# A change to a kernel

A Trainium2 kernel in Tile. Each change is traced through the code before it is run; then its result is given, and at the end why.

## The reference

~~~python
import numpy as np
import jax
import jax.numpy as jnp
def _softmax(x, axis=-1):
    return jax.nn.softmax(x, axis=axis)
def _gelu(x):
    return jax.nn.gelu(x, approximate=True)
def _silu(x):
    return jax.nn.silu(x)
def _sigmoid(x):
    return jax.nn.sigmoid(x)
def _layernorm(x, axis=-1, eps=1e-5):
    m = jnp.mean(x, axis=axis, keepdims=True)
    v = jnp.var(x, axis=axis, keepdims=True)
    return (x - m) / jnp.sqrt(v + eps)
def _scatter_add(tgt, idx, src, axis=0):
    return tgt.at[idx].add(src)
def _segment_sum(src, seg, n):
    return jax.ops.segment_sum(src, seg, n)
kernel_name = 'mk_adj_preln_d2_adj_512_650f68'
def setup_inputs(seed: int = 0):
    np.random.seed(seed)
    _w = jnp.asarray
    def _rec_inputs():
        import jax
        import jax.numpy as jnp
        _gk = jax.random.key(seed)
        x = -0.0005207 + 1.001 * jax.random.normal(jax.random.fold_in(_gk, 1), (2708, 512), jnp.float32)
        _w = (1.0 + jnp.arange(2708, dtype=jnp.float32)) ** -0.5
        _w = _w / _w.mean()
        _pij = jnp.clip(0.00590842 * _w[:, None] * _w[None, :], 0.0, 1.0)
        _a = jax.random.uniform(jax.random.fold_in(_gk, 2), (2708, 2708)) < _pij
        _af = _a.astype(jnp.float32)
        adj = _af
        return x, adj
    x, adj = _rec_inputs()
    def _L0_gnn_setup():
        import jax, jax.numpy as jnp
        import numpy as np
        NEG_INF = -10000000000.0
        LEAKY_ALPHA = 0.2
        key = jax.random.key(seed)
        k1, k2, k3, k4, k5 = jax.random.split(key, 5)
        N, F, H, D = (4096, 512, 8, 64)
        X = jax.random.normal(k1, (N, F), dtype=jnp.float32)
        A = jax.random.randint(k2, (N, N), 0, 2).astype(jnp.float32)
        W = jax.random.normal(k3, (H, F, D), dtype=jnp.float32) * (1.0 / np.sqrt(F))
        b = jnp.zeros((H, D), dtype=jnp.float32)
        a_self = jax.random.normal(k4, (H, D), dtype=jnp.float32) * (1.0 / np.sqrt(D))
        a_neigh = jax.random.normal(k5, (H, D), dtype=jnp.float32) * (1.0 / np.sqrt(D))
        return {'X': X, 'A': A, 'W': W, 'b': b, 'a_self': a_self, 'a_neigh': a_neigh}
    _L0_gnn_all = _L0_gnn_setup()
    _L0_gnn_in = {k: v for k, v in _L0_gnn_all.items() if k in ('W', 'b', 'a_self', 'a_neigh', )}
    del _L0_gnn_all
    def _L1_gnn_setup():
        import jax, jax.numpy as jnp
        import numpy as np
        N, D_IN, D_ATTN, STEPS, P_NUC, TAU = (4096, 512, 64, 2, 0.9, 1.0)
        LN_EPS = 1e-05
        def _xavier(key, shape):
            fan_in, fan_out = (shape[-2], shape[-1])
            lim = np.sqrt(6.0 / (fan_in + fan_out))
            return jax.random.uniform(key, shape, jnp.float32, -lim, lim)
        def _adj_from_feats(Xa, W1, W2, W3):
            Q = Xa @ W1
            K = Xa @ W3
            logits = Q @ W2 @ K.T / TAU
            idx = jnp.argsort(-logits, axis=1)
            vals = jnp.take_along_axis(logits, idx, axis=1)
            csum = jnp.cumsum(jax.nn.softmax(vals, axis=1), axis=1)
            k_i = jnp.sum(csum < P_NUC, axis=1) + 1
            ranks = jnp.arange(logits.shape[1])[None, :]
            keep_sorted = ranks < k_i[:, None]
            inv = jnp.argsort(idx, axis=1)
            keep = jnp.take_along_axis(keep_sorted, inv, axis=1)
            masked = jnp.where(keep, logits, -jnp.inf)
            return jax.nn.softmax(masked, axis=1)
        key = jax.random.key(seed)
        ks = jax.random.split(key, 9)
        return {'X': jax.random.normal(ks[0], (N, D_IN), jnp.float32), 'S': jax.random.uniform(ks[1], (N, N), jnp.float32), 'W1': _xavier(ks[2], (D_IN, D_ATTN)), 'W2': _xavier(ks[3], (D_ATTN, D_ATTN)), 'W3': _xavier(ks[4], (D_IN, D_ATTN)), 'U1': _xavier(ks[5], (STEPS, D_IN, D_IN)), 'U2': _xavier(ks[6], (STEPS, D_IN, D_IN)), 'U3': _xavier(ks[7], (STEPS, D_IN, D_IN)), 'gamma': jnp.ones((D_IN,), jnp.float32), 'beta': jnp.zeros((D_IN,), jnp.float32)}
    _L1_gnn_all = _L1_gnn_setup()
    _L1_gnn_in = {k: v for k, v in _L1_gnn_all.items() if k in ('W1', 'W2', 'W3', 'U1', 'U2', 'U3', 'gamma', 'beta', )}
    del _L1_gnn_all
    return {
        "x": x,
        "adj": adj,
        "L0_gnn_W": _L0_gnn_in["W"],
        "L0_gnn_b": _L0_gnn_in["b"],
        "L0_gnn_a_self": _L0_gnn_in["a_self"],
        "L0_gnn_a_neigh": _L0_gnn_in["a_neigh"],
        "L1_gnn_W1": _L1_gnn_in["W1"],
        "L1_gnn_W2": _L1_gnn_in["W2"],
        "L1_gnn_W3": _L1_gnn_in["W3"],
        "L1_gnn_U1": _L1_gnn_in["U1"],
        "L1_gnn_U2": _L1_gnn_in["U2"],
        "L1_gnn_U3": _L1_gnn_in["U3"],
        "L1_gnn_gamma": _L1_gnn_in["gamma"],
        "L1_gnn_beta": _L1_gnn_in["beta"],
    }
def reference(x, adj, L0_gnn_W, L0_gnn_b, L0_gnn_a_self, L0_gnn_a_neigh, L1_gnn_W1, L1_gnn_W2, L1_gnn_W3, L1_gnn_U1, L1_gnn_U2, L1_gnn_U3, L1_gnn_gamma, L1_gnn_beta):
    import jax
    import jax.numpy as jnp
    def _L0_gnn_ref(X, A, W, b, a_self, a_neigh):
        import jax, jax.numpy as jnp
        import numpy as np
        NEG_INF = -10000000000.0
        LEAKY_ALPHA = 0.2
        feats = jnp.einsum('nf,hfd->hnd', X, W)
        e_self = jnp.einsum('hnd,hd->hn', feats, a_self)
        e_neigh = jnp.einsum('hnd,hd->hn', feats, a_neigh)
        dense = e_self[:, :, None] + e_neigh[:, None, :]
        dense = jnp.where(dense >= 0, dense, LEAKY_ALPHA * dense)
        mask = NEG_INF * (1.0 - A)
        dense = dense + mask[None, :, :]
        attn = jax.nn.softmax(dense, axis=-1)
        out = jnp.einsum('hnm,hmd->hnd', attn, feats) + b[:, None, :]
        H, N, D = out.shape
        out = jnp.transpose(out, (1, 0, 2)).reshape(N, H * D)
        return jax.nn.relu(out)
    def _L1_gnn_ref(X, S, W1, W2, W3, U1, U2, U3, gamma, beta):
        import jax, jax.numpy as jnp
        import numpy as np
        N, D_IN, D_ATTN, STEPS, P_NUC, TAU = (4096, 512, 64, 2, 0.9, 1.0)
        LN_EPS = 1e-05
        def _xavier(key, shape):
            fan_in, fan_out = (shape[-2], shape[-1])
            lim = np.sqrt(6.0 / (fan_in + fan_out))
            return jax.random.uniform(key, shape, jnp.float32, -lim, lim)
        def _adj_from_feats(Xa, W1, W2, W3):
            Q = Xa @ W1
            K = Xa @ W3
            logits = Q @ W2 @ K.T / TAU
            idx = jnp.argsort(-logits, axis=1)
            vals = jnp.take_along_axis(logits, idx, axis=1)
            csum = jnp.cumsum(jax.nn.softmax(vals, axis=1), axis=1)
            k_i = jnp.sum(csum < P_NUC, axis=1) + 1
            ranks = jnp.arange(logits.shape[1])[None, :]
            keep_sorted = ranks < k_i[:, None]
            inv = jnp.argsort(idx, axis=1)
            keep = jnp.take_along_axis(keep_sorted, inv, axis=1)
            masked = jnp.where(keep, logits, -jnp.inf)
            return jax.nn.softmax(masked, axis=1)
        n = X.shape[0]
        S = S + jnp.eye(n, dtype=X.dtype)
        Rf = S / jnp.clip(S.sum(axis=1, keepdims=True), 1e-12)
        Rb = S / jnp.clip(S.sum(axis=0), 1e-12)[:, None]
        Xf, Xb, Xa = (X, X, X)
        Z = jnp.zeros_like(X)
        for s in range(STEPS):
            A = _adj_from_feats(Xa, W1, W2, W3)
            Xf = Rf @ Xf
            Xb = Rb @ Xb
            Xa = A @ Xa
            Z = Z + (Xf @ U1[s] + Xb @ U2[s] + Xa @ U3[s])
        Y = X + Z
        mu = Y.mean(axis=-1, keepdims=True)
        var = Y.var(axis=-1, keepdims=True)
        return (Y - mu) / jnp.sqrt(var + LN_EPS) * gamma + beta
    h = jnp.maximum(_layernorm(x, axis=-1), 0.0)
    x = x + _L0_gnn_ref(h, adj, L0_gnn_W, L0_gnn_b, L0_gnn_a_self, L0_gnn_a_neigh)
    h = jnp.maximum(_layernorm(x, axis=-1), 0.0)
    x = x + _L1_gnn_ref(h, adj, L1_gnn_W1, L1_gnn_W2, L1_gnn_W3, L1_gnn_U1, L1_gnn_U2, L1_gnn_U3, L1_gnn_gamma, L1_gnn_beta)
    return x
~~~

## The kernel

This version passes the check below. Parts that the changes do not touch are left out, as marked.

~~~python
import math
from contextlib import ExitStack
import concourse.bass as bass
import concourse.tile as tile
from concourse import mybir
from concourse.masks import make_identity
from concourse._compat import with_exitstack
F32 = mybir.dt.float32
BF16 = mybir.dt.bfloat16
I32 = mybir.dt.int32
U8 = mybir.dt.uint8
F32R = mybir.dt.float32r
AF = mybir.ActivationFunctionType
OP = mybir.AluOpType
AX = mybir.AxisListType
PSUM = bass.MemoryType.PSUM
# ... lines 17 to 21 left out
P = 128
LEAKY_ALPHA = 0.2
# ... lines 24 to 29 left out
ABOUT = (0.88, 1.0, 1.12)
# ... lines 31 to 58 left out
):
    nc = tc.nc
    N, D = x.shape
    H, _, DH = w_gat.shape
    DA = w1.shape[1]
    STEPS = u1.shape[0]
    assert D == H * DH == 512 and STEPS == 2 and DA == 64
    KD = D // P
    NT = -(-N // P)
    rows = [min(P, N - i * P) for i in range(NT)]
    cols = [slice(i * P, i * P + rows[i]) for i in range(NT)]
# ... lines 70 to 73 left out
    TG = 4
    tgroups = [list(range(g, min(g + TG, NT))) for g in range(0, NT, TG)]
    G = 2
    pairs = [list(range(g, min(g + G, NT))) for g in range(0, NT, G)]
    quads = [list(range(g, min(g + 2 * G, NT))) for g in range(0, NT, 2 * G)]
    dram = ctx.enter_context(tc.tile_pool(name="dram", bufs=1, space=DRAM))
    const = ctx.enter_context(tc.tile_pool(name="const", bufs=1))
# ... lines 81 to 90 left out
    en_d = dram.tile([H, N], F32, name="en_d")
    rank_d = dram.tile([NT * P], BF16, name="rank_d")
    ident = const.tile([P, P], F32, name="ident")
# ... lines 94 to 103 left out
    def moments(pool, src, pr):
        st = pool.tile([P, 6], F32, name="ln_st")
        mv = pool.tile([P, 2], F32, name="ln_mv")
        rs = pool.tile([P, 1], F32, name="ln_rs")
        nc.vector.bn_stats(st[:pr], src)
        nc.vector.bn_aggr(mv[:pr], st[:pr])
        nc.gpsimd.tensor_scalar(rs[:pr], mv[:pr, 1:2], LN_EPS, None, op0=OP.add)
        nc.gpsimd.tensor_tensor(rs[:pr], rs[:pr], nhalf[:pr], OP.pow)
        return mv[:pr, 0:1], rs[:pr]
    def transposed(pool, psum, src, pr, name):
        pt = psum.tile([P, KD, P], F32, name="t")
        for k in range(KD):
            nc.tensor.transpose(pt[:, k, :pr], src[:pr, k * P:(k + 1) * P], ident[:pr, :pr])
        dst = pool.tile([P, KD, P], F32, name=name)
        nc.scalar.copy(dst[:, :, :pr], pt[:, :, :pr])
        return dst
    kw = const.tile([P, KD, 2 * DA], F32, name="kw")
    def project(pool, pk, v_t, t, s):
        pr = rows[t]
        for k in range(KD):
            nc.tensor.matmul(pk[:, :pr], lhsT=kw[:, k, :], rhs=v_t[:, k, :pr], start=(k == 0), stop=(k == KD - 1))
        big = pool.tile([P, P], F32, name="kq_b")
        hl = pool.tile([P, 2, P], F32, name="kq_hl")
        if pr < P:
            nc.gpsimd.memset(hl, 0.0)
        nc.scalar.copy(hl[:, 1, :pr], pk[:, :pr])
        nc.scalar.mul(big[:, :pr], pk[:, :pr], 4097.0)
        high, x = hl[:, 0, :pr], hl[:, 1, :pr]
        nc.gpsimd.tensor_tensor(high, big[:, :pr], x, op=OP.subtract)
        nc.gpsimd.tensor_tensor(high, big[:, :pr], high, op=OP.subtract)
        nc.gpsimd.tensor_tensor(x, x, high, op=OP.subtract)
        nc.gpsimd.dma_start(out=kq_d[s][:, :, t * P:(t + 1) * P], in_=hl)
    def split_rows(pool, eng, x, t, to):
        pr = rows[t]
# ... lines 138 to 141 left out
        eng.tensor_tensor(hl[:pr, 1], x, hl[:pr, 0], op=OP.subtract)
        nc.gpsimd.dma_start(out=to[t * P:(t + 1) * P], in_=hl)
    C = 1.0 - LEAKY_ALPHA
    DV = DH + 1
    HG = 4
    hgroups = [list(range(g, min(g + HG, H))) for g in range(0, H, HG)]
    NB = -(-NT // TG)
    tchunks = []
    for c in range(NB):
        t0 = tchunks[-1][-1] + 1 if c else 0
        tchunks.append(list(range(t0, t0 + NT // NB + (c < NT % NB))))
    with ExitStack() as l0:
        big = l0.enter_context(tc.tile_pool(name="l0", bufs=1))
        fw = big.tile([P, NT, H, DV], F32, name="fw")
        kk = big.tile([P, NT, H], F32, name="kk")
        b_b = big.tile([P, D], F32, name="b_b")
        fsum = big.tile([P, D], F32, name="fsum")
        lone = big.tile([P, NT], F32, name="lone")
        lone_n = big.tile([P, NT], F32, name="lone_n")
        cpart = big.tile([P, NT, len(tchunks)], F32, name="cpart")
        nc.sync.dma_start(out=b_b, in_=row_bcast(b_gat, D))
        beta_b = big.tile([P, D], F32, name="beta_b")
# ... lines 164 to 169 stand in the diff
                    out=w_sb[:, k, :].rearrange("p (h d) -> p h d", h=H),
                    in_=w_gat[:, k * P:(k + 1) * P, :].rearrange("h p d -> p h d"),
                )
            wa = wp.tile([P, KD, 2 * H], F32, name="wa")
            for i, vec in enumerate((a_self, a_neigh)):
                v_b = pp.tile([P, D], F32, name="v_b")
                nc.sync.dma_start(out=v_b, in_=row_bcast(vec, D))
                for k in range(KD):
                    prod = pp.tile([P, D], F32, name="prod")
                    nc.vector.tensor_mul(prod, w_sb[:, k, :], v_b)
                    nc.vector.tensor_reduce(wa[:, k, i * H:(i + 1) * H],
                                            prod.rearrange("p (h d) -> p h d", h=H),
                                            axis=AX.X, op=OP.add)
            nc.sync.dma_start(out=kw[:, :, :DA], in_=w3.rearrange("(k p) a -> p k a", p=P))
            w1_sb = wp.tile([P, KD, DA], F32, name="w1_sb")
            w2_sb = wp.tile([DA, DA], F32, name="w2_sb")
            w1_t = wp.tile([DA, KD, P], F32, name="w1_t")
            nc.sync.dma_start(out=w1_sb, in_=w1.rearrange("(k p) a -> p k a", p=P))
            nc.sync.dma_start(out=w2_sb, in_=w2)
            pw_t = ps.tile([P, KD, P], F32, name="tp")[:DA]
            for k in range(KD):
                nc.tensor.transpose(pw_t[:, k], w1_sb[:, k], ident)
            nc.scalar.copy(w1_t, pw_t)
            pw = ps.tile([P, D], F32, name="pf")[:, :KD * DA].rearrange("p (k a) -> p k a", k=KD)
            for k in range(KD):
# ... lines 195 to 235 stand in the diff
            for k in range(KD):
                hsum_b = pp.tile([P, P], F32, name="hsum_b")
                nc.vector.tensor_copy(hsum_b, hsum[:, k:k + 1].to_broadcast([P, P]))
                nc.tensor.matmul(psum_f, lhsT=hsum_b, rhs=w_sb[:, k, :],
                                 start=(k == 0), stop=(k == KD - 1))
            nc.scalar.copy(fsum, psum_f)
        adjp = l0.enter_context(tc.tile_pool(name="l0adj", bufs=2))
        rbp = l0.enter_context(tc.tile_pool(name="l0r", bufs=2))
        tp = l0.enter_context(tc.tile_pool(name="l0t", bufs=10))
        work = l0.enter_context(tc.tile_pool(name="l0work", bufs=2))
        small = l0.enter_context(tc.tile_pool(name="l0small", bufs=3))
        halves = l0.enter_context(tc.tile_pool(name="l0halves", bufs=1))
        ps_o = l0.enter_context(tc.tile_pool(name="l0pso", bufs=6, space=PSUM))
        ps_t = l0.enter_context(tc.tile_pool(name="l0pst", bufs=1, space=PSUM))
        def row_sums(t):
            pr = rows[t]
            arow = adjp.tile([P, N], F32, name="arow", bufs=1)
            nc.sync.dma_start(out=arow[:pr], in_=adj[cols[t], :])
            nc.scalar.activation(arow[:pr], arow[:pr], AF.Copy, accum_out=rsum[:pr, t:t + 1])
            nc.gpsimd.tensor_scalar(lone[:pr, t:t + 1], rsum[:pr, t:t + 1], 0.0, None, op0=OP.is_equal)
            nc.gpsimd.tensor_scalar(lone_n[:pr, t:t + 1], lone[:pr, t:t + 1], float(N), None, op0=OP.mult)
        def shares(grp, n0, cw):
            r_b = rbp.tile([P, HG, 512], F32, name="r_b")
            nc.sync.dma_start(
                out=r_b[:, :len(grp), :cw],
# ... lines 261 to 283 stand in the diff
                    nc.vector.tensor_scalar(den[:pr, grp[0]:grp[-1] + 1], pn[:pr, :, DH],
                                            lone_n[:pr, t:t + 1], None, op0=OP.add)
                nc.vector.reciprocal(rden[:pr], den[:pr])
                for pn, grp in zip(pns, hgroups):
                    s = slice(grp[0], grp[-1] + 1)
                    nc.vector.scalar_tensor_tensor(o3[:pr, s, :], f3[:pr, s, :], lone[:pr, t:t + 1],
                                                   pn[:pr, :, :DH], op0=OP.mult, op1=OP.add)
                nc.gpsimd.tensor_mul(o3[:pr], o3[:pr], rden[:pr].unsqueeze(2).to_broadcast([pr, H, DH]))
                nc.gpsimd.tensor_add(o[:pr], o[:pr], b_b[:pr])
            def normed():
                xt, o = held
                nc.vector.scalar_tensor_tensor(o[:pr], o[:pr], 0.0, xt[:pr], op0=OP.max, op1=OP.add)
                held.extend(moments(small, o[:pr], pr))
                nc.gpsimd.tensor_add(xt[:pr], o[:pr], beta_b[:pr])
# ... lines 298 to 317 stand in the diff
            n0, n1 = tiles[0] * P, min((tiles[-1] + 1) * P, N)
            cw = n1 - n0
            r_bs = [shares(grp, n0, cw) for grp in hgroups[:1]]
            a_c = []
            for t in range(NT):
                pr = rows[t]
                a_c.append(adjp.tile([P, 512], F32, name="a_c", bufs=NT + 2))
                nc.sync.dma_start(out=a_c[t][:pr, :cw], in_=adj_t[cols[t], n0:n1])
# ... lines 326 to 329 left out
                nc.scalar.activation(s_c[:pr, :cw], a_c[t][:pr, :cw], AF.Copy,
                                     accum_out=cpart[:pr, t, ci:ci + 1])
                if t in tiles:
                    d = slice(t * P - n0, t * P - n0 + pr)
                    nc.gpsimd.tensor_tensor(s_c[:pr, d], s_c[:pr, d].bitcast(F32), ident[:pr, :pr], op=OP.add)
                nc.sync.dma_start(out=s_d[t * P:(t + 1) * P, n0:n0 + wide], in_=s_c[:, :wide].bitcast(F32))
            for t in tiles:
                row_sums(t)
# ... lines 338 to 344 stand in the diff
                        e = tp.tile([P, 512], F32, name="e")
                        nc.vector.scalar_tensor_tensor(e[:pr, :cw], r_b[:pr, i, :cw], kk[:pr, t, hd:hd + 1],
                                                       a_c[t][:pr, :cw], op0=OP.max, op1=OP.mult)
                        nc.tensor.matmul(po[i][:, :cw], lhsT=fw[:pr, t, hd, :], rhs=e[:pr, :cw],
                                         start=(t == 0), stop=(t == NT - 1))
                    for stage in later.pop(t, ()):
# ... lines 351 to 359 stand in the diff
        if NFULL:
            nc.vector.tensor_reduce(csum[:, :NFULL], cpart[:, :NFULL, :], axis=AX.X, op=OP.add)
        if NFULL < NT:
            nc.vector.tensor_reduce(csum[:rows[-1], NFULL:], cpart[:rows[-1], NFULL:, :], axis=AX.X, op=OP.add)
    for r, c0, c1 in [(P, 0, NFULL), (rows[-1], NFULL, NT)]:
        if c0 == c1:
            continue
        s = (slice(0, r), slice(c0, c1))
# ... lines 368 to 381 left out
    NA = len(ABOUT)
    down = const.tile([P, 1], F32, name="down")
    below_d = const.tile([P, P], BF16, name="below_d")
    with tc.tile_pool(name="ramps", bufs=1) as pool:
# ... lines 386 to 389 left out
        nc.vector.scalar_tensor_tensor(ones, across, 1.0, ident, op0=OP.mult, op1=OP.mult, accum_out=down)
        nc.vector.tensor_scalar(below_d, across, down, None, op0=OP.is_lt)
    class Logits:
# ... lines 393 to 395 left out
        def queries(self):
            _, small, _ = self.pools
            self.q = []
            for t in self.grp:
# ... lines 400 to 403 left out
                self.q.append(q)
        def products(self):
            wide, small, ps_l = self.pools
            for q, t in zip(self.q, self.grp):
                pr = rows[t]
                p = wide.tile([P, N], F32, name="p", bufs=4)
                for c0, c1 in chunks:
                    pl = ps_l.tile([P, 512], F32, name="t")
                    for i in range(2):
                        nc.tensor.matmul(pl[:, :c1 - c0], lhsT=q[:, i], rhs=self.keys[:, c0:c1],
                                         start=(i == 0), stop=(i == 1))
                    nc.scalar.copy(p[:pr, c0:c1], pl[:pr, :c1 - c0])
                self.p.append(p)
        def exp(self, looks=True):
            _, small, _ = self.pools
# ... lines 419 to 421 left out
            self.half = small.tile([P, G], F32, name="half")
            self.pts = small.tile([P, NA, 3, G], F32, name="pts")
            self.th = small.tile([P, NA, G], F32, name="th_a")
            self.thr, self.top, self.cap = (small.tile([P, G], F32, name=n) for n in ("thr", "top", "cap"))
            self.nth = small.tile([P, NA, G], F32, name="nth", bufs=1)
            self.above = small.tile([P, NA, G], F32, name="above", bufs=1)
            self.signs = small.tile([P, NA, G], F32, name="signs", bufs=1)
# ... lines 429 to 477 left out
    def search(lg, looked, early, late):
        (wide, small, _), grp, ps_, tot, thr, s = lg.pools, lg.grp, lg.p, lg.tot, lg.thr, lg.s
# ... lines 480 to 484 left out
        keep = [wide.tile([P, N], F32, name="keep") for _ in tiles]
# ... lines 486 to 572 left out
        left = vec("left")
# ... lines 574 to 614 left out
        def bisect():
# ... lines 616 to 631 left out
            half = junk.shape[1]
# ... lines 633 to 648 left out
        def finish(go):
# ... lines 650 to 708 left out
            v.tensor_tensor(over, den, cut, op=OP.subtract)
# ... lines 710 to 712 left out
        def branch(go):
# ... lines 714 to 728 left out
            for arm in tc.Switch({DVE: what}, (1 << G) + 1):
                if 0 < arm < 1 << G:
                    ties([x for x in tiles if arm >> x[0] & 1])
                elif arm == 1 << G and go == 0:
# ... lines 733 to 735 left out
                elif arm == 1 << G and go == 1:
# ... lines 737 to 739 left out
                elif arm == 1 << G:
# ... lines 741 to 743 left out
        rden = small.tile([P, G], F32, name="rden1")
        v.reciprocal(rden, den)
        return keep, rden
    for s in range(STEPS):
        last = s == STEPS - 1
        with ExitStack() as st:
            big = st.enter_context(tc.tile_pool(name=f"s{s}big", bufs=1))
            wide = st.enter_context(tc.tile_pool(name=f"s{s}wide", bufs=2))
            sp = st.enter_context(tc.tile_pool(name=f"s{s}sp", bufs=4 if last else 3))
            work = st.enter_context(tc.tile_pool(name=f"s{s}work", bufs=2))
            up = st.enter_context(tc.tile_pool(name=f"s{s}u", bufs=4))
            parts = None if last else st.enter_context(tc.tile_pool(name=f"s{s}parts", bufs=2))
            small = st.enter_context(tc.tile_pool(name=f"s{s}small", bufs=2))
            ps_t = st.enter_context(tc.tile_pool(name=f"s{s}pst", bufs=2, space=PSUM))
            ps_a = st.enter_context(tc.tile_pool(name=f"s{s}psa", bufs=2, space=PSUM))
            ps_s = st.enter_context(tc.tile_pool(name=f"s{s}pss", bufs=1, space=PSUM))
            va = big.tile([P, NT, D], F32, name="va")
            keys = big.tile([P, N], F32R, name="keys")
            h = (NT - NT % G - G) * P
            for c in (slice(0, h), slice(h, N)):
                for i in range(2):
                    nc.sync.dma_start(out=keys[i * DA:(i + 1) * DA, c].bitcast(F32), in_=kq_d[s][:DA, i, c])
            rank = big.tile([P, N], BF16, name="rank") if last else None
            def values():
                for t in range(NT):
                    nc.sync.dma_start(out=va[:rows[t], t, :], in_=(xa_d if last else va_d)[cols[t], :])
            if last:
                g_b = big.tile([P, D], F32, name="g_b")
                nc.sync.dma_start(out=g_b, in_=row_bcast(gamma, D))
            def part(half, b):
                if b // 2 >= len(quads):
                    return []
# ... lines 776 to 787 stand in the diff
                    nc.sync.dma_start(out=s_r[:, :w].bitcast(F32),
                                      in_=s_d[c * P:(c + 1) * P, quad[0] * P:quad[0] * P + w])
                    for j in range(len(quad)):
                        for h in range(2):
                            nc.tensor.matmul(half[j], lhsT=s_r[:, j * P:(j + 1) * P], rhs=hl[:, h],
                                             start=(c == 0 and h == 0), stop=(c == NT - 1 and h == 1))
                def scaled(t, ps, i, inv, to):
                    pr = rows[t]
                    x = work.tile([P, D], F32, name="xe")
                    nc.scalar.activation(x[:pr], ps[:pr], AF.Copy, scale=inv[:pr, t:t + 1])
                    nc.gpsimd.dma_start(out=xfb_d[i, cols[t], :], in_=x[:pr])
                    if not last:
                        split_rows(parts, nc.vector, x[:pr], t, to)
                steps += [lambda c=c: product(c) for c in cs]
                if last or not first:
                    for j, t in enumerate(quad):
                        if first or not last:
                            steps.append(lambda j=j, t=t: scaled(t, half[j], 0, rinv, fhl_d))
                        if not first:
                            steps.append(lambda j=j, t=t: scaled(t, half[j], 1, cinv, bhl_d))
                return steps
            def paced(steps, n):
                for step in steps[:n]:
                    step()
                del steps[:n]
            def diffused(grp):
                out_ = []
                for i in range(2):
                    for t in grp:
                        x = work.tile([P, D], F32, name=f"x{i}")
                        nc.sync.dma_start(out=x[:rows[t]], in_=xfb_d[i, cols[t], :])
                        out_.append(x)
                return out_[:len(grp)], out_[len(grp):]
            def attended(grp, keep, rden, fills, others, then):
                def turned(i, t, cs):
                    pr = rows[t]
                    pt = ps_t.tile([P, TG, P], F32, name="t")
                    at = work.tile([P, TG, P], F32, name="at")
                    for j, c in enumerate(cs):
                        nc.tensor.transpose(pt[:rows[c], j, :pr], keep[i][:pr, cols[c]], ident[:pr, :pr])
                    full = sum(rows[c] == P for c in cs)
                    for r, j0, j1 in ((P, 0, full), (rows[cs[-1]], full, len(cs))):
                        if j0 < j1:
                            nc.scalar.copy(at[:r, j0:j1, :pr], pt[:r, j0:j1, :pr])
                    return at
                steps = [(i, t, cs) for i, t in enumerate(grp) for cs in tgroups]
                at = turned(*steps[0])
                xa = []
                total = len(others)
                for n, (i, t, cs) in enumerate(steps):
                    pr = rows[t]
                    nxt = turned(*steps[n + 1]) if n + 1 < len(steps) else then()
                    if n >= 3:
                        paced(fills, 1 + i if last else 1 if n > 8 else 2)
                    if cs[0] == 0:
                        pa = ps_a.tile([P, D], F32, name="a")
                    for j, c in enumerate(cs):
                        nc.tensor.matmul(pa[:pr], lhsT=at[:rows[c], j, :pr], rhs=va[:rows[c], c, :],
                                         start=(c == 0), stop=(c == NT - 1))
                    if not last:
                        paced(others, 1 + i)
                    elif i or len(grp) == 1:
                        paced(others, (total + 10) // 13)
                    if cs[-1] == NT - 1:
                        xa.append(work.tile([P, D], F32, name="xa"))
                        nc.scalar.activation(xa[i][:pr], pa[:pr], AF.Copy, scale=rden[:pr, i:i + 1])
                        if not last:
                            nc.gpsimd.dma_start(out=xa_d[cols[t], :], in_=xa[i][:pr])
                    at = nxt
                return xa, at
            def turned_rows(grp, v):
                return [transposed(up, ps_t, v[i], rows[t], "v_t") for i, t in enumerate(grp)]
            def mixed(grp, v_t, xb, xa, others, fills):
                pz = [ps_a.tile([P, D], F32, name="a") for _ in grp]
                for n, u in enumerate((u1, u2, u3)):
                    nxt = turned_rows(grp, (xb, xa)[n]) if n < 2 else None
                    for k in range(KD):
                        u_k = up.tile([P, D], F32, name="u_k", bufs=4 if last else 3)
                        nc.sync.dma_start(out=u_k, in_=u[s, k * P:(k + 1) * P, :])
                        for i, t in enumerate(grp):
                            nc.tensor.matmul(pz[i][:rows[t]], lhsT=v_t[i][:, k, :rows[t]], rhs=u_k,
                                             start=(n == 0 and k == 0), stop=(n == 2 and k == KD - 1))
                        paced(others, 1)
                        if n < 2 and k < 3:
                            paced(fills, 1)
                    if n == 2 and not last:
                        for i, t in enumerate(grp):
                            project(small, ps_t.tile([P, 512], F32, name="t"), v_t[i], t, s + 1)
                    v_t = nxt
                out_ = []
                for i, t in enumerate(grp):
                    pr = rows[t]
                    y = work.tile([P, D], F32, name="yo")
                    nc.scalar.copy(y[:pr], pz[i][:pr])
                    z = work.tile([P, D], F32, name="xw", bufs=2) if last else va[:, t, :]
                    if last:
                        nc.sync.dma_start(out=z[:pr], in_=y_d[cols[t], :])
                    nc.gpsimd.tensor_tensor(y[:pr], y[:pr], z[:pr], op=OP.add)
                    if not last:
                        nc.gpsimd.dma_start(out=y_d[cols[t], :], in_=y[:pr])
                    out_.append((t, y))
                return out_
            def normed(t, y):
                pr = rows[t]
                mean, rs = moments(small, y[:pr], pr)
                xb = work.tile([P, D], F32, name="xw", bufs=2)
                nc.sync.dma_start(out=xb[:pr], in_=xb_d[cols[t], :])
                def rest():
                    nc.vector.scalar_tensor_tensor(y[:pr], y[:pr], mean, g_b[:pr], op0=OP.subtract, op1=OP.mult)
                    nc.vector.scalar_tensor_tensor(y[:pr], y[:pr], rs, xb[:pr], op0=OP.mult, op1=OP.add)
                    nc.gpsimd.dma_start(out=out[cols[t], :], in_=y[:pr])
                return rest
            def ranks():
                same = wide.tile([P, N], F32, name="keep")
                mask = wide.tile([P, N], F32, name="keep").bitcast(BF16)[:, :(NT + 1) * P]
                junk = wide.tile([P, -(-N // 4) * 2], F32, name="junk", bufs=1).bitcast(BF16)[:, :N]
# ... lines 904 to 909 left out
                for c0, c1 in chunks:
                    pl = ps_t.tile([P, 512], F32, name="t")
                    nc.tensor.matmul(pl[:, :c1 - c0], lhsT=ramp, rhs=keys[:, c0:c1], start=True, stop=True)
                    nc.scalar.copy(same[:, c0:c1], pl[:, :c1 - c0])
                for cs in tgroups:
                    pt = ps_t.tile([P, TG, P], F32, name="t")
                    for j, c in enumerate(cs):
                        nc.tensor.transpose(pt[:rows[c], j], same[:, cols[c]], ident)
                    full = [c for c in cs if rows[c] == P]
                    for r, c0, c1 in ((P, cs[0], cs[0] + len(full)), (rows[cs[-1]], cs[0] + len(full), cs[-1] + 1)):
                        if c0 < c1:
                            nc.scalar.copy(own[:r, c0:c1], pt[:r, c0 - cs[0]:c1 - cs[0], 0])
                def counted(ts):
                    for t in ts:
                        pr = rows[t]
# ... lines 925 to 929 left out
                def spread():
                    pt = ps_t.tile([P, TG, P], F32, name="t")
                    nc.tensor.transpose(pt[:NT, 0], rk, ident)
                    rk_t = small.tile([NT, P], BF16, name="rk_t", bufs=1)
                    nc.scalar.copy(rk_t, pt[:NT, 0])
                    nc.sync.dma_start(out=rank_d.rearrange("(t p) -> t p", p=P), in_=rk_t)
                    nc.sync.dma_start(out=rank, in_=row_bcast(rank_d, N))
# ... lines 937 to 939 left out
            pools = (wide, small, ps_t)
            NP = len(pairs)
            with tc.manual_schedule(engines={PE, ACT, DVE, SP}):
                counted, spread = ranks() if last else (None, None)
                lg = [Logits(pools, s, grp, keys, rank) for grp in pairs[:1]]
                lg[0].queries()
                lg[0].products()
                steps = lg[0].exp(looks=False)
                if last:
                    counted()
                for step in steps:
                    step()
                half = []
                lg += [Logits(pools, s, grp, keys, rank) for grp in pairs[1:2]]
                lg[1].queries()
                for step in part(half, 0):
                    step()
# ... lines 957 to 972 stand in the diff
                        return lambda: [rest() for rest in norms]
                    def late(g=g):
                        if g >= 0:
                            keep, rden = ready
# ... lines 977 to 988 stand in the diff
                        for rest in norms:
                            rest()
                        late()
                if last:
                    for rest in [normed(t, y) for t, y in done]:
                        rest()
# ... lines 995 to 998 left out
def kernel(**inputs):
# ... lines 1000 to 1006 left out
    for name in _INS:
# ... lines 1008 to 1010 left out
        args.append(nc.dram_tensor(f"in_{name}_dram", a.shape, _mybir.dt.from_np(a.dtype), kind="ExternalInput").ap())
    for i, (shape, dtype) in enumerate(_OUTS):
        dt = _mybir.dt.from_np(_np.dtype(dtype))
        args.append(nc.dram_tensor(f"out_{i}_dram", shape, dt, kind="ExternalOutput").ap())
# ... lines 1015 to 1019 left out
~~~

## The check

Each version is built for the chip and then run in the instruction-level simulator with its race detector on. The run must end, and the outputs must be finite and agree with the reference within bounds. A version can fail by a data race, a semaphore race, a deadlock, NaN or inf, wrong values, a read of memory that it has not written, or a refusal by the build. The simulator fills memory that was never written with NaN and refuses most reads of bytes that still belong to an earlier tile. Tile gives a tile its slot at its first write; tiles of one tag take their slots in the order in which the code first writes them, while other ready work may be reordered; a deadlock over slots is found when the kernel is built.

## Change 1, to the kernel above

~~~diff
--- before.py
+++ after.py
@@ -164,6 +164,16 @@
         nc.sync.dma_start(out=beta_b, in_=row_bcast(beta, D))
         with tc.tile_pool(name="l0w", bufs=1) as wp, tc.tile_pool(name="l0p", bufs=2) as pp, \
                 tc.tile_pool(name="l0ps", bufs=2, space=PSUM) as ps:
+            def cleared(t):
+                pr = rows[t]
+                xt = pp.tile([P, D], F32, name="xt", bufs=3)
+                nc.sync.dma_start(out=xt[:pr], in_=x[cols[t], :])
+                h = pp.tile([P, D], F32, name="h", bufs=3)
+                mean, rs = moments(pp, xt[:pr], pr)
+                nc.vector.tensor_scalar(h[:pr], xt[:pr], mean, rs, op0=OP.subtract, op1=OP.mult)
+                nc.gpsimd.tensor_scalar(h[:pr], h[:pr], 0.0, None, op0=OP.max)
+                return h
+            hts = [cleared(t) for t in range(min(2, NT))]
             w_sb = wp.tile([P, KD, D], F32, name="w_sb")
             for k in range(KD):
                 nc.sync.dma_start(
@@ -195,41 +205,44 @@
                 nc.tensor.matmul(pw[:, k], lhsT=w1_t[:, k], rhs=w2_sb, start=True, stop=True)
             nc.scalar.copy(kw[:, :, DA:], pw)
             hs = wp.tile([P, KD, NT], F32, name="hs")
-            r_t = wp.tile([H, N], F32, name="r_t")
             for t in range(NT):
                 pr = rows[t]
-                xt = pp.tile([P, D], F32, name="xt", bufs=3)
-                nc.sync.dma_start(out=xt[:pr], in_=x[cols[t], :])
-                h = pp.tile([P, D], F32, name="h")
-                mean, rs = moments(pp, xt[:pr], pr)
-                nc.vector.tensor_scalar(h[:pr], xt[:pr], mean, rs, op0=OP.subtract, op1=OP.mult)
-                nc.gpsimd.tensor_scalar(h[:pr], h[:pr], 0.0, None, op0=OP.max)
+                h = hts[t]
                 pt = ps.tile([P, KD, P], F32, name="tp")
                 h_t = pp.tile([P, KD, P], F32, name="h_t")
                 for k in range(KD):
                     nc.tensor.transpose(pt[:, k, :pr], h[:pr, k * P:(k + 1) * P], ident[:pr, :pr])
+                if t + 2 < NT:
+                    hts.append(cleared(t + 2))
                 for k in range(KD):
                     nc.scalar.activation(h_t[:, k, :pr], pt[:, k, :pr], AF.Copy,
                                          accum_out=hs[:, k, t:t + 1])
                 pf = ps.tile([P, D], F32, name="pf")
-                pe = ps.tile([P, H], F32, name="pe")
-                pr_t = ps.tile([H, P], F32, name="pr_t")
-                for k in range(KD):
-                    nc.tensor.matmul(pe[:pr], lhsT=h_t[:, k, :pr], rhs=wa[:, k, H:],
-                                     start=(k == 0), stop=(k == KD - 1))
-                for k in range(KD):
-                    nc.tensor.matmul(pr_t[:, :pr], lhsT=wa[:, k, :H], rhs=h_t[:, k, :pr],
-                                     start=(k == 0), stop=(k == KD - 1))
+                pe = ps.tile([P, 2 * H], F32, name="pe")
                 for k in range(KD):
                     nc.tensor.matmul(pf[:pr], lhsT=h_t[:, k, :pr], rhs=w_sb[:, k, :],
                                      start=(k == 0), stop=(k == KD - 1))
-                nc.scalar.activation(fw[:pr, t, :, DH], pe[:pr], AF.Exp)
-                nc.scalar.activation(kk[:pr, t, :], pe[:pr], AF.Exp, scale=-C)
-                nc.scalar.activation(r_t[:, cols[t]], pr_t[:, :pr], AF.Exp, scale=C)
+                for k in range(KD):
+                    nc.tensor.matmul(pe[:pr], lhsT=h_t[:, k, :pr], rhs=wa[:, k, :],
+                                     start=(k == 0), stop=(k == KD - 1))
+                nc.scalar.activation(fw[:pr, t, :, DH], pe[:pr, H:], AF.Exp)
+                nc.scalar.activation(kk[:pr, t, :], pe[:pr, H:], AF.Exp, scale=-C)
+                if t % TG == 0:
+                    es = pp.tile([P, TG, H], F32, name="es")
+                    if t + TG > NT or rows[min(t + TG, NT) - 1] < P:
+                        nc.gpsimd.memset(es, 0.0)
+                nc.scalar.copy(es[:pr, t % TG, :], pe[:pr, :H])
+                if t % TG == TG - 1 or t == NT - 1:
+                    pr_t = ps.tile([TG * H, P], F32, name="pr_t")
+                    nc.tensor.transpose(pr_t, es.rearrange("p t h -> p (t h)"), ident)
+                    r_t = pp.tile([TG * H, P], F32, name="r_t")
+                    nc.scalar.activation(r_t, pr_t, AF.Exp, scale=C)
+                    for j in range(t % TG + 1):
+                        c = t - t % TG + j
+                        nc.sync.dma_start(out=en_d[:, cols[c]], in_=r_t[j * H:(j + 1) * H, :rows[c]])
                 nc.vector.tensor_mul(fw[:pr, t, :, :DH],
                                      pf[:pr].rearrange("p (h d) -> p h d", h=H),
                                      fw[:pr, t, :, DH:].to_broadcast([pr, H, DH]))
-            nc.sync.dma_start(out=en_d, in_=r_t)
             hsum = wp.tile([P, KD], F32, name="hsum")
             nc.vector.tensor_reduce(hsum, hs, axis=AX.X, op=OP.add)
             psum_f = ps.tile([P, D], F32, name="pf")
@@ -261,23 +274,23 @@
                 in_=bass.AP(tensor=en_d.tensor, offset=en_d.offset + grp[0] * N + n0,
                             ap=[[0, P], [N, len(grp)], [1, cw]]))
             return r_b
-        def finished(t, o_t, c0):
+        def finished(t, o_t, c0, bank):
             pr = rows[t]
             f3 = fsum.rearrange("p (h d) -> p h d", h=H)
             pns, held = [], []
             def turned():
-                xt = work.tile([P, D], F32, name="xt0")
+                xt = work.tile([P, D], F32, name="xt0", bufs=3)
                 nc.sync.dma_start(out=xt[:pr], in_=x[cols[t], :])
                 held.append(xt)
                 for g, grp in enumerate(hgroups):
-                    pn = ps_t.tile([P, 512], F32, name=f"pn{g}")
+                    pn = bank(g)
                     pns.append(pn[:, :HG * DV].rearrange("p (h d) -> p h d", h=HG))
                     for i, hd in enumerate(grp):
                         nc.tensor.transpose(pns[g][:pr, i, :], o_t[:, hd, c0:c0 + pr], ident[:DV, :DV])
             def shared():
                 den = small.tile([P, H], F32, name="den")
                 rden = small.tile([P, H], F32, name="rden")
-                o = work.tile([P, D], F32, name="o")
+                o = work.tile([P, D], F32, name="o", bufs=3)
                 held.append(o)
                 o3 = o.rearrange("p (h d) -> p h d", h=H)
                 for pn, grp in zip(pns, hgroups):
@@ -298,20 +311,20 @@
                 nc.gpsimd.dma_start(out=xb_d[cols[t], :], in_=xt[:pr])
             def cleared():
                 _, o, mean, rs = held
-                v = work.tile([P, D], F32, name="v")
+                v = work.tile([P, D], F32, name="v", bufs=3)
                 held.append(v)
                 nc.vector.tensor_scalar(o[:pr], o[:pr], mean, rs, op0=OP.subtract, op1=OP.mult)
                 nc.scalar.activation(v[:pr], o[:pr], AF.Relu)
                 nc.gpsimd.dma_start(out=va_d[cols[t], :], in_=v[:pr])
             def asked():
                 v = held[4]
-                pt = ps_t.tile([P, 512], F32, name="pn0").rearrange("p (k d) -> p k d", k=KD)
+                pt = bank(0).rearrange("p (k d) -> p k d", k=KD)
                 for k in range(KD):
                     nc.tensor.transpose(pt[:, k, :pr], v[:pr, k * P:(k + 1) * P], ident[:pr, :pr])
-                v_t = work.tile([P, KD, P], F32, name="v_t", bufs=1)
+                v_t = work.tile([P, KD, P], F32, name="v_t", bufs=2)
                 nc.scalar.copy(v_t[:, :, :pr], pt[:, :, :pr])
                 split_rows(halves, nc.gpsimd, v[:pr], t, vhl_d)
-                project(halves, ps_t.tile([P, 512], F32, name="pn1"), v_t, t, 0)
+                project(halves, bank(1), v_t, t, 0)
             return [turned, shared, normed, cleared, asked]
         later = {}
         for ci, tiles in enumerate(tchunks):
@@ -338,7 +351,7 @@
             r_bs += [shares(grp, n0, cw) for grp in hgroups[1:]]
             o_t = work.tile([DV, H, 512], F32, name="o_t", bufs=1)
             for grp, r_b in zip(hgroups, r_bs):
-                po = [ps_o.tile([DV, 512], F32, name="po") for _ in grp]
+                po = [ps_o.tile([P, 512], F32, name="po")[:DV] for _ in grp]
                 for t in range(NT):
                     pr = rows[t]
                     for i, hd in enumerate(grp):
@@ -351,9 +364,14 @@
                         stage()
                 for i, hd in enumerate(grp):
                     nc.scalar.copy(o_t[:, hd, :cw], po[i][:, :cw])
+            final = ci == len(tchunks) - 1
             for i, t in enumerate(tiles):
-                for n, stage in enumerate(finished(t, o_t, t * P - n0)):
-                    later.setdefault(i * 5 + n, []).append(stage)
+                if final:
+                    bank = lambda g: ps_o.tile([P, 512], F32, name="po")
+                else:
+                    bank = lambda g: ps_t.tile([P, 512], F32, name=f"pn{g}")
+                for n, stage in enumerate(finished(t, o_t, t * P - n0, bank)):
+                    later.setdefault(n if final else i * 5 + n, []).append(stage)
         for n in sorted(later):
             for stage in later[n]:
                 stage()
@@ -776,12 +794,12 @@
                 quad = quads[b // 2]
                 first = b % 2 == 0
                 w = len(quad) * P
-                if last or first:
-                    half[:] = [ps_s.tile([P, D], F32, name=f"q{i}") for i in range(len(quad))]
                 hl_d = (fhl_d if first else bhl_d) if last else vhl_d
                 cs = range(NT) if last else range(0, NT // 2) if first else range(NT // 2, NT)
                 steps = []
                 def product(c):
+                    if c == 0:
+                        half[:] = [ps_s.tile([P, D], F32, name=f"q{i}") for i in range(len(quad))]
                     hl = sp.tile([P, 2, D], F32R, name="hl", bufs=3)
                     nc.sync.dma_start(out=hl.bitcast(F32), in_=hl_d[c * P:(c + 1) * P])
                     s_r = sp.tile([P, 2 * G * P], F32R, name="s_r")
@@ -957,16 +975,19 @@
                 values()
                 done = []
                 ready = None
+                looks, left = [], []
                 for g in range(-1, NP):
                     fills = []
                     if g + 2 < NP:
                         lg[g + 2].products()
+                    paced(looks, len(looks))
                     if g + 3 < NP:
                         lg.append(Logits(pools, s, pairs[g + 3], keys, rank))
                         lg[g + 3].queries()
                     norms = [normed(t, y) for t, y in done] if last else []
                     done = []
-                    others = part(half, g + 2)
+                    others = left + part(half, g + 2)
+                    left = []
                     def early(g=g):
                         if g + 2 < NP:
                             fills.extend(lg[g + 2].exp())
@@ -977,12 +998,15 @@
                             xf, xb = diffused(pairs[g])
                             xa, v_t = attended(pairs[g], keep, rden, fills, others, lambda: turned_rows(pairs[g], xf))
                             done.extend(mixed(pairs[g], v_t, xb, xa, others, fills))
-                        elif last:
+                            paced(others, len(others))
+                            paced(fills, len(fills))
+                            return
+                        if last:
                             spread()
-                        if g < 0:
-                            paced(fills, len(fills))
-                        paced(others, len(others))
-                        paced(fills, len(fills))
+                        paced(fills, 5 + G * NA)
+                        paced(others, NT if last else NT - NT // 2)
+                        looks.extend(fills)
+                        left.extend(others)
                     if g + 1 < NP:
                         ready = search(lg[g + 1], g >= 0, early, late)
                     else:
~~~

### Trace

1. The hunks, in order:
   - l0 setup: `cleared(t)` is issued two tiles ahead; `h` goes to `bufs=3`.
   - Projection: `pe` becomes `[P, 2*H]`; new `es`, `pr_t` `[TG*H, P]` and per-group `r_t`; `en_d` is written per tile.
   - `finished` takes `bank`; `xt0`, `o`, `v` go to `bufs=3`, `v_t` to 2.
   - `po` is allocated as `[P, 512]` and sliced to `[:DV]`.
   - The last chunk runs its stages level by level, on `po` banks.
   - `part` allocates `half` inside `product(c)` at `c == 0`.
   - The main loop gains `looks` and `left`, which carry steps from one trip to the next, and `late` is restructured.

2. Setup prefetch. N = 2708 gives NT = 22, with `rows[21]` = 20. `hts` starts with tiles 0 and 1. Trip t transposes `hts[t]` and then calls `cleared(t + 2)`. At t = 0 slots 0, 1 and 2 are held. At t = 1 the fourth `h` takes tile 0's slot, whose transposes are already written. Trip 19 issues tile 21, and trips 20 and 21 issue none. The order of first writes has no cycle.

3. Are all of `es` and `pr_t` defined? Groups 0-3 through 16-19 fill all four columns with 128 rows. At t = 20, `t + TG` = 24 > 22, so the memset runs first and tiles 20 and 21 overwrite part of it. The transpose takes [128, 32] with the 128-wide identity and gives [32, 128]. `r_t[j*H:(j+1)*H, :rows[c]]` goes to `en_d[:, cols[c]]`, 20 columns for c = 21, so every column of `en_d` is written. Columns `:H` of `wa` are `a_self`, as the old `pr_t` used, and `H:` are `a_neigh`, as the old `pe` used. GpSimd touches only SBUF here, and ScalarE reads PSUM legally.

4. PSUM in setup: `tp`, `pf`, `pe` and `pr_t`, two each, make 8 banks. In l0: 6 `po` plus `pn0` and `pn1` make 8. `pf` and `pe` are in different banks, so a start flag in one does not clear the other; the Trainium skill's PSUM page makes the cleared region one bank. This closes.

5. Does the last chunk run out of slots? NB = 6, and the chunk sizes are 4, 4, 4, 4, 3, 3, so the last holds 19, 20, 21. Three `turned` calls take six `po` banks after the last `nc.scalar.copy(o_t...)` has released them. Three `shared` calls then read them all. The seventh `po` comes in `asked`, later. `xt0`, `o` and `v` hold three tiles each with three slots, and `small` has `bufs=3` for `den`, `ln_mv` and `ln_rs`. No deadlock arises. `bank` is passed as an argument, so late binding does no harm.

6. SBUF growth in l0: three slots of 2048 bytes and one `v_t` of 2048 make 8192 bytes. Printed tiles come to roughly 200,000 bytes against about 208 KiB. `s_c` and some const tiles are in left-out lines, so the total cannot be formed; nothing printed exceeds the limit.

7. `half` in `part`. At s = 0, b even covers c = 0..10 and allocates at c = 0; b odd covers 11..21 and reuses the same list. At s = 1 both cover 0..21 and allocate at c = 0. `scaled` reads `half[j]` when called. Carried steps precede the next `product(0)` in `left + part(half, g + 2)`, so they see the right banks. The allocation closes.

8. Which steps are carried? At s = 0, g = -1, `others = part(half, 1)`: quad 0, `first` false. It holds 11 `product` steps, then for j = 0..3 two `scaled` steps each, 19 in all. `late` skips the `g >= 0` branch and runs `paced(others, NT if last else NT - NT // 2)`, which is 22 - 11 = 11 steps. Exactly the products run. The eight `scaled` steps go to `left`. Formerly `paced(others, len(others))` ran all 19.

9. Does anything read what those eight steps write before they run? `scaled` is the writer: `nc.gpsimd.dma_start(out=xfb_d[i, cols[t], :], in_=x[:pr])`, for i = 0 and 1 and tiles 0..3. At g = 0, `others = left + part(half, 2)`. Before `late`, `paced(looks, len(looks))` runs only `fills`. `early` extends `fills` and returns the norms lambda; `search` is not given `others`. Then `late(0)` begins with `xf, xb = diffused(pairs[0])`, which issues `nc.sync.dma_start(out=x[:rows[t]], in_=xfb_d[i, cols[t], :])` for tiles 0 and 1. Only after that does `attended(..., others, ...)` pace the first `scaled` step.

10. Could an earlier write cover rows 0..255 of `xfb_d`? `part(half, 0)` at s = 0 has `first` true and `last` false, so `if last or not first` adds no `scaled`. No printed l0 stage writes `xfb_d`; those write `xb_d`, `va_d`, `vhl_d` and `kq_d`. So the four loads at g = 0 have no writer ahead of them in program order. Dependencies follow that order: the later `scaled` DMA becomes a write after the read, which cannot feed it.

11. Middle trip: for g >= 0 `late` drains `others` completely, so at g = 1 and later the `scaled` steps of an odd b precede the next `diffused`. At s = 1, g = -1, 22 products run and four `scaled` steps with i = 1 are carried past `diffused(pairs[0])`. That would read step 0's backward values for tiles 0 and 1, a second fault that gives finite wrong data, but comes later.

12. `looks`: at s = 0 the remainder of `fills` from g = -1 runs at g = 0 before `search(lg[1])`, so `lg[1]`'s steps are done before its search. The hand-over of `fills` itself keeps its order, as far as printed lines show.

13. Forecast: the l0 changes hold. The first fault is the read of `xfb_d` rows 0..255 in `diffused(pairs[0])` at step 0, certain on every schedule, since its writers are in `left`. It is a read of never-written memory; NaN in the output would be only its consequence. The stale read of step 1 ranks behind it.

Verdict before the run: it reads memory that it has not written, or goes out of bounds (chance of passing: 4 in 100).

### Result

The version produced NaN or inf.

~~~text
NonfiniteError: xfb_d_69 has 65536 nan elements, 100%
~~~

## Trying a fix

Step 9 found it: `xfb_d_69` is `xfb_d`, and 65536 is 128 × 512, one tile's load in `diffused(pairs[0])`, wholly unwritten. A repair must run `left` before `late(0)`. Draining it beside `looks` keeps the carry and also mends the slip in step 11.

~~~diff
--- before.py
+++ after.py
@@ -982,4 +982,5 @@
                         lg[g + 2].products()
                     paced(looks, len(looks))
+                    paced(left, len(left))
                     if g + 3 < NP:
                         lg.append(Logits(pools, s, pairs[g + 3], keys, rank))
@@ -987,6 +988,5 @@
                     norms = [normed(t, y) for t, y in done] if last else []
                     done = []
-                    others = left + part(half, g + 2)
-                    left = []
+                    others = part(half, g + 2)
                     def early(g=g):
                         if g + 2 < NP:
~~~

All eight carried `scaled` steps of step 0, and the four of step 1, now precede `diffused(pairs[0])` in program order, so its loads wait for their writers. They also precede the next `product(0)`, so `half` still names the right banks. No tile is added. What remains is a fault hidden behind the first: the order of `looks` against left-out lines of `exp` and `search`. Chance of passing: 85 in 100.

The patched version passed the check.

The pass confirms that the loads now find written rows. The repair of the stale read in step 1 follows from the code; no run tested it alone, and the patched version was not run on a chip. The patch cures the fault. "A repair must run `left` before `late(0)`" is too strict: running it inside `late(0)` ahead of `diffused` would do. The steps of tiles 2 and 3 could wait until `attended`, ahead of the next `product(0)`, so the patch orders more than the loads of `diffused(pairs[0])` need. The forecast's risk rested on left-out lines.

## Why change 1 failed

The rule stated under "The check" is that unwritten memory holds NaN. Dependencies follow written order, so a writer issued behind its reader cannot feed it. Before the change `paced(others, len(others))` in trip -1 protected the load.

By the code a chip would be harmed (not run): the load takes whatever DRAM holds, and Tile does not restore the intended order.

The trace in hindsight. The trace had the cause right but not the kind of failure: the check reported NaN. Steps 8 to 10 decided it and hold. Step 13 names the fault rightly, since the memory was unwritten, but the verdict drawn from it expected a report of an unwritten read. The check stopped instead with `NonfiniteError` on `xfb_d` itself. The pass supports steps 2 to 7, with the l0 hunks unchanged. Steps 6 and 12 leaned on left-out lines.

To carry over. When a change carries part of a list of deferred steps into the next trip, list what the carried steps write and check that every reader that needs those values, DRAM loads included, is issued after them, first of all in the first trip.
